# A change to a kernel

A Trainium2 kernel in raw Bass. Each change is traced through the code before it is run; then its result is given, and at the end why.

## The inputs

From the reference program:

~~~python
kernel_name = 'mk_vit_tower_d2_tok_img4096_r4_0674cf'
~~~

The reference program's inputs, by name, type and shape:

~~~text
x: float32 [16, 128, 64, 2]
L0_tok_log_dt: float32 [128]
L0_tok_B: float32 [128, 64, 2]
L0_tok_inv_A_real: float32 [128, 64]
L0_tok_A_imag: float32 [128, 64]
L0_attn_Wq: float32 [1024, 1024]
L0_attn_Wk: float32 [1024, 256]
L0_attn_Wv: float32 [1024, 256]
L0_attn_Wo: float32 [1024, 1024]
L0_ffn_route_w: float32 [8, 1024]
L0_ffn_A: float32 [8, 16, 1024]
L0_ffn_Bw: float32 [8, 1024, 16]
L1_ffn_W_base: float32 [1024, 1024]
L1_ffn_b_base: float32 [1024]
L1_ffn_enc0: float32 [32, 1024]
L1_ffn_enc1: float32 [8, 1024]
L1_ffn_coefs0: float32 [3, 1024, 32]
L1_ffn_coefs1: float32 [3, 1024, 8]
L1_ffn_mask0: bool [3, 1024, 32]
L1_ffn_mask1: bool [3, 1024, 8]
~~~

## The kernel

This version passes the check below. Parts that the changes do not touch are left out, as marked.

~~~python
import math
from contextlib import ExitStack
import numpy as np
import concourse.bass as bass
from concourse import mybir
DEBUG = None
FLAG_FROM = 0.0
F32 = mybir.dt.float32
F32R = mybir.dt.float32r
U32 = mybir.dt.uint32
U8 = mybir.dt.uint8
ALU = mybir.AluOpType
ACT = mybir.ActivationFunctionType
AX = mybir.AxisListType
P = 128
C, T, N = 16, 128, 64
L = 1024
KC = L // P
HEADS, KV, DH = 32, 8, 32
GRP = HEADS // KV
NQKV = L + 2 * KV * DH
# ... lines 22 to 27 left out
LB = 128
LA = L // LB
HC = 8
NCH = T // HC
def s4d_phase(nc, d, cst, s4d_out, weff_out, qbuf, wload):
    ctx = ExitStack()
    with ctx:
        sb = lambda name, shape, dt=F32: ctx.enter_context(nc.sbuf_tensor(name, shape, dt))
        sem = lambda name: ctx.enter_context(nc.semaphore(name))
        ident, iota_b, quarter, avec, qturn, rbig = (cst[name] for name in ("ident", "iota_b", "quarter", "avec", "qturn", "rbig"))
# ... lines 38 to 62 left out
        def q_pair(i):
            return Q[:, bass.ds(q_at(2 * i + 1), 2 * HC), :]
# ... lines 65 to 69 left out
        ps = ctx.enter_context(nc.psum_tensor("ps", [P, 8, 512], F32))
        B_W = 4
        NP = NCH // 2
        EARLY = 2
        d_co = sem("d_co"); d_ba = [sem("d_ba0"), sem("d_ba1")]; d_wb = [sem("d_wb0"), sem("d_wb1")]; d_ws = [sem("d_ws0"), sem("d_ws1")]
        s_c = sem("s_c"); s_mf = sem("s_mf"); s_ws = sem("s_ws"); s_ba = sem("s_ba"); s_wfe = sem("s_wfe"); s_wm = sem("s_wm"); s_we = sem("s_we")
        s_td = sem("s_td"); s_ang1 = sem("s_ang1"); s_rnd = sem("s_rnd"); s_dr = sem("s_dr")
        d_cst = sem("d_cst"); d_par = sem("d_par"); d_x = sem("d_x"); d_st = [sem("d_st0"), sem("d_st1")]
        s_dve = sem("s_dve"); s_exp1 = sem("s_exp1"); s_rate = sem("s_rate"); s_exp2 = sem("s_exp2")
        s_ang = sem("s_ang"); s_sin = sem("s_sin"); s_xs = sem("s_xs"); s_w = sem("s_w")
        s_tr = sem("s_tr"); s_ev = sem("s_ev"); s_turn = sem("s_turn"); s_qs = sem("s_qs"); s_a1 = sem("s_a1")
        s_dec = sem("s_dec"); s_qd = sem("s_qd"); s_g1 = sem("s_g1"); s_g2 = sem("s_g2"); s_g = sem("s_g"); s_mm = sem("s_mm")
        s_st = sem("s_st")
        NB_TR = 1 + C // 4 + C // 4 + LA // 4 + LA // 4
        with nc.Block() as block:
            @block.sync
            def _(sp):
                for name in cst:
                    sp.dma_start(cst[name][:, :], d[name]).then_inc(d_cst, 16)
# ... lines 89 to 99 left out
                def load_block(i, half):
                    cols = bass.ds(i * P, P)
                    sp.dma_start(wb[:, half, :, :], d["L1_ffn_W_base"][half * 512:half * 512 + 512, cols].rearrange("(k p) n -> p k n", p=P)).then_inc(d_wb[half], 16)
                    sp.dma_start(enc[0:R0, half, :], d["L1_ffn_enc0"][:, cols]).then_inc(d_wb[half], 16)
                    sp.dma_start(enc[R0:RR, half, :], d["L1_ffn_enc1"][:, cols]).then_inc(d_wb[half], 16)
                for half in range(2):
                    load_block(0, half)
                for k in range(2, KC):
                    sp.wait_ge(s_ba, k - 1)
                    sp.dma_start(basis[:, k % 2, :], d["basis"][k * P:(k + 1) * P, :]).then_inc(d_ba[k % 2], 16)
                def store_weights(dc, half):
                    sp.wait_ge(s_we, 2 * dc + half + 1)
                    sp.dma_start(weff_out[bass.ds(dc, 1), :, half * 512:half * 512 + 512].rearrange("o p n -> (o p) n"), wst[:, half, :]).then_inc(d_ws[half], 16)
                def next_block(dc, half):
                    sp.wait_ge(s_wm, 2 * dc + half + 1)
                    load_block(dc + 1, half)
                for dc in range(EARLY):
                    for half in range(2):
                        next_block(dc, half)
                        store_weights(dc, half)
                def store(i, weights, more, loads):
                    for par in range(2):
                        sp.wait_ge(s_st, 4 * i + 2 * par + 2)
                        dst = s4d_out[:, :, bass.ds((i * 2 + par) * HC, HC), :].rearrange("c a t b -> (c a) (t b)")
                        sp.dma_start(dst, ST[:, par, :]).then_inc(d_st[par], 16)
                        if weights:
                            store_weights(i + EARLY, par)
                        if more:
                            next_block(i + EARLY, par)
                    for k in loads:
                        wload(sp, k)
# ... lines 131 to 137 stand in the diff
                sp.wait_ge(d_st[1], 16 * NCH // 2)
            @block.vector
            def _(dve):
                n = [0]
                def link(ins):
                    n[0] += 1
                    ins.then_inc(s_dve, 1)
                    dve.wait_ge(s_dve, n[0])
                V = nc.vector
                dve.wait_ge(d_cst, 16 * len(cst))
                dve.wait_ge(d_par, 64)
                dve.wait_ge(s_exp1, 1)
                link(V.tensor_scalar(dtAr[:, :], Ar[:, :], dt[:, 0:1], -1.0, ALU.mult, ALU.mult))
                V.tensor_tensor(dec[:, :, :], dtAr[:, :].unsqueeze(1).to_broadcast([P, LA, N]),
                                avec[:, :].unsqueeze(2).to_broadcast([P, LA, N]), ALU.mult).then_inc(s_rate, 1)
                link(V.tensor_scalar(th[:, :], Aim[:, :], dt[:, 0:1], None, ALU.mult))
                link(V.tensor_scalar(th[:, :], th[:, :], 1.0 / (2 * math.pi), None, ALU.mult))
                link(V.tensor_scalar(u[:, :], th[:, :], ROUND, ROUND, ALU.add, ALU.subtract))
                link(V.tensor_tensor(th[:, :], th[:, :], u[:, :], ALU.subtract))
                for r in range(2):
                    V.tensor_copy(Td[:, 0, :, r], th[:, :])
                    last = V.tensor_copy(Td[:, 1, :, r], dtAr[:, :])
                last.then_inc(s_td, 1)
                link(V.tensor_scalar(t128[:, :], th[:, :], float(LB), None, ALU.mult))
                link(V.tensor_scalar(u[:, :], t128[:, :], ROUND, ROUND, ALU.add, ALU.subtract))
                link(V.tensor_tensor(t128[:, :], t128[:, :], u[:, :], ALU.subtract))
                link(V.tensor_scalar(u[:, :], t128[:, :], 1.0 / LB, None, ALU.mult))
                link(V.tensor_tensor(ang[:, 1, :, :], u[:, :].unsqueeze(1).to_broadcast([P, LA, N]),
                                     avec[:, :].unsqueeze(2).to_broadcast([P, LA, N]), ALU.mult))
# ... lines 167 to 220 left out
                with dve.Fori(1, NP) as i:
# ... lines 222 to 224 left out
                def mix(i):
                    for par in range(2):
# ... lines 227 to 229 left out
                        hs = bass.ds(k * HC, HC)
                        V.tensor_tensor(G[:, par, :, :, :], xT[:, hs, :].unsqueeze(3).to_broadcast([P, HC, C, LA]),
                                        W1T[:, hs, :].unsqueeze(2).to_broadcast([P, HC, C, LA]), ALU.mult).then_inc(s_g1, 1)
                        if isinstance(i, int) and i == 0 and par == 0:
                            dve.wait_ge(s_qs, NP)
                        dve.wait_ge(s_dec, k + 1)
                        V.tensor_copy(rnd[:, par:par + 1], rnd[:, 2:3])
                        V.tensor_tensor(Qd[:, par, :, :], Q[:, bass.ds(q_at(k), HC), :], Ed[:, par, :, :], ALU.mult).then_inc(s_qd, 1)
# ... lines 238 to 244 left out
            def _(pool):
# ... lines 246 to 248 left out
                def angles(i):
                    rate = TT[:, 0, bass.ds(i * HC, HC)].unsqueeze(2).to_broadcast([P, HC, LB])
                    G.tensor_tensor(Q[:, bass.ds(q_at(i), HC), :], iota, rate, ALU.mult).then_inc(s_a1, 1)
# ... lines 252 to 264 left out
                def exponents(i):
                    rate = TT[:, 1, bass.ds((i * 2 + 1) * HC, HC)].unsqueeze(2).to_broadcast([P, HC, LB])
                    G.tensor_tensor(Ed[:, 1, :, :], iota, rate, ALU.mult).then_inc(s_dr, 1)
                def mix(i, ahead):
                    for par in range(2):
# ... lines 270 to 272 left out
                        hs = bass.ds(k * HC, HC)
# ... lines 274 to 284 left out
            def _(pe):
                pe.wait_ge(d_cst, 16 * len(cst))
                bank = [0]
                def tr(srcs):
# ... lines 289 to 291 left out
                    for k, src in enumerate(srcs):
                        last = nc.tensor.transpose(ps[:, b, k * P:(k + 1) * P], src, ident[:, :])
# ... lines 294 to 298 left out
                for src in (X, XS):
                    for c in range(0, C, 4):
                        tr([src[:, c + k, :, :].rearrange("p n r -> p (n r)") for k in range(4)])
                pe.wait_ge(s_w, 1)
                for src in (W1, W2):
                    for a in range(0, LA, 4):
                        tr([src[:, a + k, :, :].rearrange("p n r -> p (n r)") for k in range(4)])
# ... lines 306 to 323 left out
                for dc in range(EARLY):
                    for half in range(2):
                        weights(dc, half)
                def mm(i, more):
                    for par in range(2):
# ... lines 329 to 339 left out
                        if more:
                            weights(i + EARLY, par)
                mm(0, True)
                with pe.Fori(1, KC - EARLY) as i:
                    mm(i, True)
                for i in range(KC - EARLY, NP):
                    mm(i, False)
            @block.scalar
            def _(act):
# ... lines 349 to 375 left out
                def decays(k):
                    for j in range(HC):
                        last = A(Ed[:, k % 2, j, :], iota_b[:, :], ACT.Exp, scale=TT[:, 1, bass.ds(k * HC + j, 1)])
# ... lines 379 to 389 left out
                with act.Fori(0, NP - EARLY) as i:
# ... lines 391 to 393 left out
                for dc in range(EARLY):
                    sines(NP - EARLY + dc)
                    evict_weights(dc, 0)
                    evict_weights(dc, 1)
                def next_decays(i, par):
                    if par:
                        act.wait_ge(s_dr, i)
                        A(Ed[:, 1, :, :], Ed[:, 1, :, :], ACT.Exp).then_inc(s_dec, 1)
                    else:
                        act.wait_ge(s_qd, 2 * i - 1)
                        decays(2 * i)
                def stage(i, ahead, weights):
                    for par in range(2):
                        if ahead:
                            next_decays(i + 1, par)
                        if not (isinstance(i, int) and i == 0):
                            act.wait_ge(d_st[par], 16 * i)
                        for q in range(HC // 4):
                            act.wait_ge(s_mm, 4 * i + 2 * par + q + 1)
                            A(ST[:, par, q * 512:(q + 1) * 512], ps[:, par * 2 + q, :], ACT.Copy).then_inc(s_st, 1)
                        if weights:
                            evict_weights(i + EARLY, par)
                stage(0, True, True)
                with act.Fori(1, KC - EARLY) as i:
                    stage(i, True, True)
                for i in range(KC - EARLY, NP):
                    stage(i, i < NP - 1, False)
def count(i, per, extra):
# ... lines 422 to 428 stand in the diff
        sem = lambda name: ctx.enter_context(nc.semaphore(name))
        ident, nhalf, eps = cst["ident"], cst["nhalf"], cst["eps"]
        h3 = HO[:, :].rearrange("p (c l) -> p c l", l=L)
        NG = HEADS // 4
# ... lines 433 to 439 stand in the diff
        qT = sb("qT", [P, 2, 4, T]); kT = sb("kT", [P, 2, 4, T])
        vnew = sb("vnew", [P, KV * DH]); Vhi = sb("Vhi", [P, KV * DH], F32R); Vlo = sb("Vlo", [P, KV * DH], F32R)
        mx = sb("mx", [P, 2, 4]); pr = sb("pr", [P, 2, 4, T]); phi = sb("phi", [P, 2, 4 * T], F32R); plo = sb("plo", [P, 2, 4 * T], F32R)
        rsum = sb("rsum", [P, 2, 4])
        ps = ctx.enter_context(nc.psum_tensor("ps1", [P, 8, 512], F32))
        B_R, B_Q, B_S, B_PT, B_PV = 0, 2, 4, 6, 7
        PV_BANK = [B_PV] * (NG - 2) + [B_S, B_S + 1]
        KVD = KV * DH
        SPLIT = (slice(0, 5), slice(5, KC))
        FREE = C - KC * NQKV // L
        d_c = sem("d_c"); d_h = sem("d_h")
        s_ln = sem("s_ln"); s_mv = sem("s_mv"); s_rs = sem("s_rs"); s_xn = sem("s_xn"); s_zero = sem("s_zero")
        s_tr = sem("s_tr1"); s_rev = sem("s_rev"); s_qkv = sem("s_qkv"); s_rp = sem("s_rp"); s_qk = sem("s_qk"); s_vn = sem("s_vn"); s_v = sem("s_v")
        s_tx = sem("s_tx"); s_txe = sem("s_txe"); s_xlo = sem("s_xlo")
        s_whi = sem("s_whi"); s_wlo = [sem("s_wlo0"), sem("s_wlo1")]
        s_sc = sem("s_sc"); s_msk = sem("s_msk"); s_mx = sem("s_mx"); s_nmx = sem("s_nmx"); s_exp = sem("s_exp"); s_rc = sem("s_rc"); s_pn = sem("s_pn"); s_pt = sem("s_pt")
        s_pte = sem("s_pte"); s_pv = sem("s_pv"); s_pve = sem("s_pve"); s_phi = sem("s_phi"); s_vhi = sem("s_vhi"); s_pvd = sem("s_pvd")
        def wait(eng, s, i, per, extra):
            if late_enough(i, per, extra):
                eng.wait_ge(s, count(i, per, extra))
        def by_head(x, m):
            return x.rearrange("p (jj gi e) -> p jj gi e", gi=4, e=DH) if m else x.rearrange("p (h e) -> p h e", e=DH)
        def rotated(m):
            if m == 0:
                return by_head(qk[:, 0:KVD], 0)
            return qk[:, KVD + (m - 1) * 512:KVD + m * 512].rearrange("p (gi jj e) -> p jj gi e", gi=4, e=DH)
        with nc.Block() as block:
            @block.sync
            def _(sp):
                def load(c):
                    sp.dma_start(h3[:, bass.ds(c, 1), :].rearrange("p o (a b) -> p (o a) b", b=LB),
                                 s4d_out[bass.ds(c, 1), :, :, :].rearrange("o a t b -> t (o a) b")).then_inc(d_h, 16)
                load(0)
                for t, name in ((mask, "mask"), (cosr, "cosr"), (sinr, "sinr")):
                    sp.dma_start(t[:, :], d[name]).then_inc(d_c, 16)
                with sp.Fori(1, FREE) as c:
                    sp.wait_ge(d_h, c * 16)
                    load(c)
                for j in range(2):
                    sp.wait_ge(s_wlo[j], 3)
                with sp.Fori(FREE, C) as c:
# ... lines 481 to 486 stand in the diff
                ops.tensor_tensor(wlo[:, k, n], wraw[:, k, n], whi[:, k, n].bitcast(F32), ALU.subtract).then_inc(s_wlo[j], 1)
            @block.gpsimd
            def _(pool):
                G = nc.gpsimd
                def norm(i):
                    pool.wait_ge(s_mv, i + 1)
                    G.tensor_tensor(ve[:, :], mv[:, 1:2], eps[:, :], ALU.add).then_inc(s_rs, 1)
                    pool.wait_ge(s_rs, i * 2 + 1)
                    G.tensor_tensor(rs[:, :], ve[:, :], nhalf[:, :], ALU.pow).then_inc(s_rs, 1)
                def rope(i, m):
                    pool.wait_ge(s_rp, i * 3 + m + 1)
                    out, b = rotated(m), by_head(rp[:, m % 2, 0:512 if m else KVD], m)
                    G.tensor_tensor(out, out, b, ALU.add).then_inc(s_qk, 1)
                def probabilities(i, g):
                    pool.wait_ge(s_rc, i * NG + g + 1)
                    tile = pr[:, g % 2, :, :]
                    G.tensor_tensor(tile, tile, rsum[:, g % 2, :].unsqueeze(2).to_broadcast([P, 4, T]), ALU.mult).then_inc(s_pn, 1)
                def body(i, first, second, ahead):
                    for s in range(1, NG + 1):
                        if ahead and s == 5:
                            norm(i + 1)
                        if second:
                            probabilities(i - 1, s - 1)
                        if first and s == 2:
                            rope(i, 0)
                        if first and s == 6:
                            rope(i, 1)
                    if first:
# ... lines 515 to 526 left out
            def _(dve):
                V = nc.vector
                def stats(i):
                    dve.wait_ge(d_h, (i + 1) * 16)
                    V.bn_stats(st[:, 0, :], h3[:, bass.ds(i, 1), 0:512])
                    V.bn_stats(st[:, 1, :], h3[:, bass.ds(i, 1), 512:1024]).then_inc(s_ln, 1)
# ... lines 533 to 535 left out
                def normalise(i):
                    dve.wait_ge(s_rs, i * 2 + 2)
                    wait(dve, s_tx, i, 2, 0)
                    V.tensor_scalar(xn[:, :], h3[:, bass.ds(i, 1), :], mv[:, 0:1], rs[:, 0:1], ALU.subtract, ALU.mult).then_inc(s_xn, 1)
                def rope(i, m):
                    if isinstance(i, int) and i == 0 and m == 0:
                        dve.wait_ge(d_c, 48)
                    dve.wait_ge(s_qkv, i * 3 + m + 1)
# ... lines 544 to 548 left out
                    src = ps[:, B_Q + m % 2, 0:w]
                    out = rotated(m)
                    shape = [P] + list(out.shape)[1:]
                    cos = cosr[:, :].unsqueeze(1)
                    V.tensor_tensor(out, by_head(src, m), (cos.unsqueeze(1) if m else cos).to_broadcast(shape), ALU.mult)
                    src, b = (x.rearrange("p (h e) -> p h e", e=DH) for x in (src, rp[:, m % 2, 0:w]))
                    for half in range(2):
                        other = slice((1 - half) * 16, (1 - half) * 16 + 16)
                        own = slice(half * 16, half * 16 + 16)
                        last = V.tensor_tensor(b[:, :, own], src[:, :, other],
                                               sinr[:, own].unsqueeze(1).to_broadcast([P, w // DH, 16]), ALU.mult)
                    last.then_inc(s_rp, 1)
                def low_x(i):
                    wait(dve, s_qkv, i, 3, 0)
# ... lines 563 to 573 left out
                def last_outputs(i):
                    dve.wait_ge(s_pv, i * NG + NG)
                    for jj in range(4):
                        rows = slice(32 * jj, 32 * jj + 32)
                        last = V.tensor_copy(h3[rows, bass.ds(i, 1), (NG - 1) * T:NG * T], ps[rows, PV_BANK[NG - 1], jj * T:(jj + 1) * T])
# ... lines 579 to 632 left out
            def _(pe):
# ... lines 634 to 653 left out
                def project(i, steps, split):
                    for step in steps:
# ... lines 656 to 667 left out
                        M(out, xhi[:, k, :], whi[:, k, n], start=(k == 0), stop=False)
                        M(out, xhi[:, k, :], wlo[:, k, n], start=False, stop=False)
                        last = M(out, xlo[:, k, :], whi[:, k, n], start=False, stop=(k == KC - 1))
                        if k == KC - 1:
                            last.then_inc(s_qkv, 1)
# ... lines 673 to 738 left out
            def _(act):
                A = nc.scalar.activation
                def evict_x(i):
                    wait(act, s_qkv, i, 3, 0)
# ... lines 743 to 745 left out
                def high_part(m):
                    for k in SPLIT:
                        n = slice(m * 512, m * 512 + 512)
                        A(whi[:, k, n], wraw[:, k, n], ACT.Copy).then_inc(s_whi, 1)
                def evict_qk(i, m):
                    act.wait_ge(s_tr, i * 3 + m + 1)
                    if m == 0:
                        wait(act, s_sc, i, NG, 0)
                        for jj in range(4):
                            rows = slice(32 * jj, 32 * jj + 32)
                            A(kT[rows, :, jj, :], ps[rows, B_R, 0:2 * T].rearrange("p (j t) -> p j t", t=T), ACT.Copy).then_inc(s_rev, 1)
# ... lines 757 to 769 left out
                def outputs(i, g):
                    act.wait_ge(s_pv, i * NG + g + 1)
                    for jj in range(4):
                        rows = slice(32 * jj, 32 * jj + 32)
                        last = A(h3[rows, bass.ds(i, 1), g * T:(g + 1) * T], ps[rows, PV_BANK[g], jj * T:(jj + 1) * T], ACT.Copy)
# ... lines 775 to 777 left out
                        for s in range(NG):
                            if s >= 4:
                                outputs(i - 1, s - 4)
                            if s >= 2:
                                evict_pT(i - 1, s - 2)
                            exps(i - 1, s)
                        outputs(i - 1, NG - 4)
                        evict_pT(i - 1, NG - 2)
                    if ahead:
                        evict_x(i + 1)
                    if second:
                        evict_pT(i - 1, NG - 1)
                        outputs(i - 1, NG - 3)
                    if first:
                        evict_qk(i, 0)
                        evict_qk(i, 1)
                    if second:
                        outputs(i - 1, NG - 2)
                    if first:
                        evict_qk(i, 2)
                act.wait_ge(d_w, 48 * KC)
                high_part(0)
                evict_x(0)
                high_part(1)
                high_part(2)
                act.wait_ge(s_zero, 1)
                body(0, True, False, True)
                body(1, True, True, True)
                with act.Fori(2, C - 1) as i:
# ... lines 807 to 813 stand in the diff
        sem = lambda name: ctx.enter_context(nc.semaphore(name))
        ident, eps, nhalf = cst["ident"], cst["eps"], cst["nhalf"]
        h3 = HO[:, :].rearrange("p (c l) -> p c l", l=L)
        EA = E + E * R
# ... lines 818 to 824 stand in the diff
        ra = sb("ra", [P, EA]); top = sb("top", [P, 8]); at = sb("at", [P, 8], U32); atf = sb("atf", [P, 1])
# ... lines 826 to 832 stand in the diff
        s_wht = sem("s_wht"); s_whe = sem("s_whe"); s_up = sem("s_up"); s_out = sem("s_out2")
        def wait(eng, s, i, per, extra):
            if late_enough(i, per, extra):
                eng.wait_ge(s, count(i, per, extra))
# ... lines 837 to 853 stand in the diff
                load(0)
                with sp.Fori(1, C) as c:
                    sp.wait_ge(s_res, c * 2)
                    load(c)
                sp.wait_ge(d_h, C * 16)
            def low_parts(eng, ops, j):
                for jh in range(2):
                    k = slice(4 * jh + 2 * j, 4 * jh + 2 * j + 2)
                    eng.wait_ge(s_whi, 2 * jh + j + 1)
                    ops.tensor_tensor(wlo[:, k, :], wo[:, k, :], whi[:, k, :].bitcast(F32), ALU.subtract).then_inc(s_wlo[j], 1)
            @block.gpsimd
            def _(pool):
                def own(i):
                    for part in range(2):
                        w = slice(part * 512, part * 512 + 512)
                        pool.wait_ge(s_ohi, i * 2 + part + 1)
                        nc.gpsimd.tensor_tensor(olo[:, w], h3[:, bass.ds(i, 1), w], ohi[:, w].bitcast(F32), ALU.subtract).then_inc(s_oc, 1)
                own(0)
                low_parts(pool, nc.gpsimd, 1)
                def body(i, ahead):
                    if ahead:
                        own(i + 1)
                    pool.wait_ge(s_mv, i + 1)
                    nc.gpsimd.tensor_tensor(ve[:, :], mv[:, 1:2], eps[:, :], ALU.add).then_inc(s_rs, 1)
                    pool.wait_ge(s_rs, i * 2 + 1)
                    nc.gpsimd.tensor_tensor(rs[:, :], ve[:, :], nhalf[:, :], ALU.pow).then_inc(s_rs, 1)
                with pool.Fori(0, C - 1) as i:
                    body(i, True)
                body(C - 1, False)
            @block.vector
            def _(dve):
                V = nc.vector
                low_parts(dve, V, 0)
                def residual(i, half):
                    w = slice(half * 512, half * 512 + 512)
                    if half == 0:
                        dve.wait_ge(d_h, i * 16 + 16)
# ... lines 891 to 893 left out
                    V.tensor_tensor(h3[:, bass.ds(i, 1), w], ps[:, B_O + half, :], h0[:, w], ALU.add).then_inc(s_res, 1)
                def stats(i):
                    dve.wait_ge(s_res, i * 2 + 2)
                    V.tensor_copy(nop[:, 1:2], eps[:, :])
                    for half in range(2):
                        last = V.bn_stats(st[:, half, :], h3[:, bass.ds(i, 1), half * 512:half * 512 + 512])
# ... lines 900 to 903 left out
                def normalise(i):
                    dve.wait_ge(s_rs, i * 2 + 2)
                    wait(dve, s_tn, i, 2, 0)
                    V.tensor_scalar(xn[:, :], h3[:, bass.ds(i, 1), :], mv[:, 0:1], rs[:, 0:1], ALU.subtract, ALU.mult).then_inc(s_xn, 1)
                def choose(i):
                    if isinstance(i, int) and i == 0:
                        dve.wait_ge(d_c, 16 * (3 + KC))
# ... lines 911 to 915 left out
                    V.max_index(at[:, :], top[:, :], ra[:, 0:E]).then_inc(s_top, 1)
                    dve.wait_ge(s_top, i * 4 + 2)
                    V.tensor_copy(atf[:, :], at[:, 0:1]).then_inc(s_top, 1)
# ... lines 919 to 923 left out
                def finish(i):
                    for half in range(2):
                        w = slice(half * 512, half * 512 + 512)
                        dve.wait_ge(s_up, i * 2 + half + 1)
                        o = h3[:, bass.ds(i, 1), w]
# ... lines 929 to 945 left out
            def _(pe):
                M = nc.tensor.matmul
                def adapters():
                    pe.wait_ge(d_c, 16 * (3 + KC))
# ... lines 950 to 958 left out
                def transposes(done, bank, src, half):
                    for k in range(4):
                        last = nc.tensor.transpose(ps[:, bank + half, k * P:(k + 1) * P], src[:, (4 * half + k) * P:(4 * half + k + 1) * P], ident[:, :])
                    last.then_inc(done, 1)
                def output(i, half, chunks, split):
                    for k in chunks:
# ... lines 965 to 971 left out
                        M(out, ohi[:, o], whi[:, k, n], start=(k == 0), stop=False)
                        M(out, ohi[:, o], wlo[:, k, n], start=False, stop=False)
                        last = M(out, olo[:, o], whi[:, k, n], start=False, stop=(k == KC - 1))
# ... lines 975 to 978 left out
                def body(i, first, second):
# ... lines 980 to 992 left out
                    if second:
                        pe.wait_ge(s_tne, i * 2)
                        wait(pe, s_rae, i, 1, -1)
                        for k in range(KC):
                            last = M(ps[:, B_RA, 0:EA], xT[:, k, :], adapt[:, k, :], start=(k == 0), stop=(k == KC - 1))
# ... lines 998 to 1006 left out
                    if second:
                        pe.wait_ge(s_whe, i)
                        for half in range(2):
                            M(ps[:, B_UP + half, :], whT[:, :], up[:, half * 512:half * 512 + 512], start=True, stop=True).then_inc(s_up, 1)
# ... lines 1011 to 1016 left out
            def _(act):
                A = nc.scalar.activation
                def own(i, part):
# ... lines 1020 to 1024 left out
                    A(ohi[:, w], h3[:, bass.ds(i, 1), w], ACT.Copy).then_inc(s_ohi, 1)
                own(0, 0)
                own(0, 1)
                for jh in range(2):
                    act.wait_ge(d_wo[jh], 64)
                    for k in (4 * jh, 4 * jh + 2):
                        A(whi[:, k:k + 2, :], wo[:, k:k + 2, :], ACT.Copy).then_inc(s_whi, 1)
                for n in range(2 * KC):
                    k, bank = n % KC, 4 + n % 4
                    act.wait_ge(s_str, n + 1)
                    if n < KC:
                        A(adapt[:, k, :], ps[:, bank, 0:EA], ACT.Copy).then_inc(s_sev, 1)
                    else:
                        A(up[:, k * P:(k + 1) * P], ps[:, bank, 0:P], ACT.Copy).then_inc(s_sev, 1)
# ... lines 1039 to 1067 left out
def correlation_phase(nc, d, cst, HO, vals, idxs, means, rstds, prefetch):
    ctx = ExitStack()
    with ctx:
        sb = lambda name, shape, dt=F32: ctx.enter_context(nc.sbuf_tensor(name, shape, dt))
        sem = lambda name: ctx.enter_context(nc.semaphore(name))
        ident, eps, nhalf = cst["ident"], cst["eps"], cst["nhalf"]
        h3 = HO[:, :].rearrange("p (c l) -> p c l", l=L)
# ... lines 1075 to 1084 left out
        ps = ctx.enter_context(nc.psum_tensor("ps4", [P, 8, 512], F32))
        B_T, B_F, B_E, B_O = 0, 2, 6, 7
        d_c = sem("d_c4")
        s_ln = sem("s_ln4"); s_mv = sem("s_mv4"); s_rs = sem("s_rs4"); s_y = sem("s_y4"); s_keep = sem("s_keep"); s_ev = sem("s_ev4")
        s_fe = sem("s_fe"); s_od = sem("s_od"); s_fo = sem("s_fo"); s_t = sem("s_t4"); s_te = sem("s_te4"); s_f = sem("s_f4"); s_sq = sem("s_sq")
        s_pw = sem("s_pw"); s_inv = sem("s_inv"); s_even = sem("s_even"); s_corr = sem("s_corr"); s_mid = sem("s_mid"); s_max = sem("s_max"); s_idx = sem("s_idx")
        s_kv = sem("s_kv"); s_sq0 = sem("s_sq0")
# ... lines 1092 to 1097 left out
        with nc.Block() as block:
            @block.sync
            def _(sp):
                for t, name in ((fwd, "fwd"), (signs, "signs"), (nyq, "nyq"), (invE, "invE"), (invX, "invX"), (invO, "invO")):
                    sp.dma_start(t[tuple([slice(None)] * len(t.shape))], d[name]).then_inc(d_c, 16)
                prefetch(sp)
            @block.gpsimd
            def _(pool):
                G = nc.gpsimd
                def norm(t):
# ... lines 1108 to 1112 left out
                    G.tensor_copy(rstds[:, bass.ds(t, 1)], rs[:, :])
                    G.tensor_copy(means[:, bass.ds(t, 1)], mv[:, 0:1]).then_inc(s_keep, 1)
# ... lines 1115 to 1148 left out
            def _(dve):
                V = nc.vector
                def stats(t):
                    wait(dve, s_keep, t, 1, 0)
                    V.tensor_copy(nop[:, 1:2], eps[:, :])
                    for half in range(2):
                        last = V.bn_stats(st[:, half, :], h3[:, bass.ds(t, 1), half * 512:half * 512 + 512])
# ... lines 1156 to 1159 left out
                def fold_tile(t, k):
                    dve.wait_ge(s_rs, t * 2 + 2)
                    wait(dve, s_od, t, 1, 0)
                    V.tensor_scalar(y[:, :], h3[:, bass.ds(t, 1), :], mv[:, 0:1], rs[:, 0:1], ALU.subtract, ALU.mult).then_inc(s_y, 1)
# ... lines 1164 to 1197 left out
            def _(pe):
# ... lines 1199 to 1208 left out
                def forward(g, j):
# ... lines 1210 to 1214 left out
                    for part in range(2):
                        wait(pe, s_sq, g, 8, 2 * j + part - 3)
                        out = ps[:, B_F + 2 * (j % 2) + part, :]
                        src = 2 * odd + part
                        M(out, fwd[:, src, 0, cols], src_T[:, 2 * src, :], start=True, stop=False)
# ... lines 1220 to 1224 left out
                        last = M(out, fwd[:, src, 1, cols], src_T[:, 2 * src + 1, :], start=False, stop=True)
# ... lines 1226 to 1240 left out
                pe.wait_ge(d_c, 96)
# ... lines 1242 to 1279 left out
def shift_phase(nc, d, cst, HO, vals, idxs, means, rstds, scale, shift, weff, d_weff, whi, wlo):
    ctx = ExitStack()
    with ctx:
        sb = lambda name, shape, dt=F32: ctx.enter_context(nc.sbuf_tensor(name, shape, dt))
        sem = lambda name: ctx.enter_context(nc.semaphore(name))
        ident = cst["ident"]
        h3 = HO[:, :].rearrange("p (c l) -> p c l", l=L)
# ... lines 1287 to 1292 left out
        ps = ctx.enter_context(nc.psum_tensor("ps5", [P, 512], F32))
        s = sem("s_chain5"); s_d = sem("s_diff"); s_e = sem("s_exp5"); s_f = sem("s_flag"); s_ft = sem("s_flagT"); s_r = sem("s_roll"); s_hi = sem("s_hi5")
        with nc.Block() as block:
            @block.scalar
            def _(act):
# ... lines 1298 to 1300 left out
                for k in range(0, KC, 2):
                    nc.scalar.activation(whi[:, k:k + 2, :], weff[:, k:k + 2, :], ACT.Copy).then_inc(s_hi, 1)
            @block.gpsimd
            def _(pool):
                for k in range(0, KC // 2, 2):
                    pool.wait_ge(s_hi, k // 2 + 1)
                    nc.gpsimd.tensor_tensor(wlo[:, k:k + 2, :], weff[:, k:k + 2, :], whi[:, k:k + 2, :].bitcast(F32), ALU.subtract)
# ... lines 1308 to 1312 left out
            def _(dve):
# ... lines 1314 to 1358 left out
                with dve.If(general > 0):
# ... lines 1360 to 1375 left out
                    with dve.Fori(0, C) as t:
                        tile = h3[:, bass.ds(t, 1), :]
                        at = t * per_tile + base
                        after(at)
                        V.tensor_scalar(y[:, :], tile, means[:, bass.ds(t, 1)], rstds[:, bass.ds(t, 1)], ALU.subtract, ALU.mult).then_inc(s_r, 1)
                        with dve.Fori(0, 2 * NV) as q:
                            here = at + 1 + q * per_shift
                            after(here)
                            V.tensor_copy(ra[:, :], y[:, :]).then_inc(s_r, 1)
                            for k in range(10):
                                sh = 1 << k
                                bit = bits[:, bass.ds(t, 1), bass.ds(q, 1), k]
                                nbit = nbits[:, bass.ds(t, 1), bass.ds(q, 1), k]
# ... lines 1389 to 1394 left out
                            V.scalar_tensor_tensor(tile, ra[:, :], wv[:, bass.ds(t, 1), bass.ds(q, 1)], tile, ALU.mult, ALU.add).then_inc(s_r, 1)
                    V.memset(scale[:, :], 1.0)
                    V.memset(shift[:, :], 0.0)
def output_phase(nc, d, cst, HO, scale, shift, work, whi, wlo, out):
    ctx = ExitStack()
    with ctx:
        sb = lambda name, shape, dt=F32: ctx.enter_context(nc.sbuf_tensor(name, shape, dt))
        sem = lambda name: ctx.enter_context(nc.semaphore(name))
        ident, eps, nhalf = cst["ident"], cst["eps"], cst["nhalf"]
        h2 = HO[:, :].rearrange("p (c l) -> p c l", l=L)
# ... lines 1405 to 1409 left out
        ps = ctx.enter_context(nc.psum_tensor("ps7", [P, 8, 512], F32))
        d_b = sem("d_b7"); d_out = [sem("d_out0"), sem("d_out1")]
        s_h = sem("s_h7"); s_ln = sem("s_ln7"); s_mv = sem("s_mv7"); s_rs = sem("s_rs7"); s_xn = sem("s_xn7"); s_hb = sem("s_hb7")
        s_t = sem("s_t7"); s_te = sem("s_te7"); s_lo = sem("s_lo7"); s_wlo = sem("s_wlo7"); s_mm = sem("s_mm7"); s_o = sem("s_o7")
# ... lines 1414 to 1416 left out
        NP = C // 2
# ... lines 1418 to 1422 left out
        with nc.Block() as block:
            @block.sync
            def _(sp):
                sp.dma_start(bias[:, :], d["L1_ffn_b_base"].rearrange("(a n) -> a n", a=1).to_broadcast([P, L])).then_inc(d_b, 16)
                def store(i):
                    for p in range(2):
                        sp.wait_ge(s_o, i * 4 + 2 * p + 2)
                        sp.dma_start(out[bass.ds(i * 2 + p, 1), :, :].rearrange("o t l -> t (o l)"), o[:, p, :]).then_inc(d_out[p], 16)
                with sp.Fori(0, NP) as i:
                    store(i)
                for p in range(2):
                    sp.wait_ge(d_out[p], 16 * NP)
            @block.gpsimd
            def _(pool):
# ... lines 1437 to 1447 left out
                pairs(pool, body, NP - 1)
            @block.vector
            def _(dve):
                V = nc.vector
                def norm(i, p):
                    wait(dve, s_hb, i, 2, p - 1)
                    V.tensor_scalar(h3[:, p, :], h2[:, bass.ds(i * 2 + p, 1), :], scale[:, bass.ds(i * 2 + p, 1)], shift[:, bass.ds(i * 2 + p, 1)],
# ... lines 1455 to 1466 left out
                def low_part(k):
                    V.tensor_tensor(wlo[:, k:k + 2, :], work[:, k:k + 2, :], whi[:, k:k + 2, :].bitcast(F32), ALU.subtract).then_inc(s_wlo, 1)
# ... lines 1469 to 1484 left out
                def body(i):
# ... lines 1486 to 1493 left out
                    if isinstance(i, int) and i == NP:
                        add(NP - 1, 0)
                        add(NP - 1, 1)
# ... lines 1497 to 1503 left out
                with dve.Fori(2, NP) as i:
                    body(i)
                body(NP)
            @block.tensor
            def _(pe):
# ... lines 1509 to 1517 left out
                def product(i, p, half):
# ... lines 1519 to 1521 left out
                    for k in range(KC):
# ... lines 1523 to 1525 left out
                        M(sums, xhi[:, p, k, :], whi[:, k, n], start=(k == 0), stop=False)
                        M(sums, xhi[:, p, k, :], wlo[:, k, n], start=False, stop=False)
                        last = M(sums, xlo[:, p, k, :], whi[:, k, n], start=False, stop=(k == KC - 1))
# ... lines 1529 to 1539 left out
                with pe.Fori(1, NP - 1) as i:
                    body(i, True)
                body(NP - 1, False)
            @block.scalar
            def _(act):
# ... lines 1545 to 1550 left out
                pairs(act, body, NP - 1)
# ... lines 1552 to 1574 left out
    m = np.arange(K2)[None, :].astype(np.int64)
    turn = 2 * math.pi / L
    fwd = np.stack([np.cos(turn * (2 * n * m % L)), np.sin(turn * (2 * n * m % L)),
                    np.cos(turn * (n * (2 * m + 1) % L)), np.sin(turn * ((n + 1) * (2 * m + 1) % L))])
    fwd[1, 0, :] = 0.0
    fwd[1, 0, 0] = 1.0
    c["fwd"] = np.ascontiguousarray(fwd.reshape(4, 2, P, K2).transpose(2, 0, 1, 3)).astype(np.float32)
    c["signs"] = ((-1.0) ** np.arange(K2))[None, :].astype(np.float32)
    c["nyq"] = np.ascontiguousarray(((-1.0) ** np.arange(K2)).reshape(2, P, 1).transpose(1, 0, 2)).astype(np.float32)
    lag = np.arange(K2 + 1)[None, :].astype(np.int64)
    m = np.arange(K2)[:, None].astype(np.int64)
    inv_e = 2.0 / L * np.cos(turn * (2 * m * lag % L))
    inv_e[0] /= 2
    inv_o = 2.0 / L * np.cos(turn * ((2 * m + 1) * lag[:, :K2] % L))
    c["invE"] = np.ascontiguousarray(inv_e.reshape(2, P, K2 + 1).transpose(1, 0, 2)).astype(np.float32)
    c["invO"] = np.ascontiguousarray(inv_o.reshape(2, P, K2).transpose(1, 0, 2)).astype(np.float32)
    c["invX"] = np.where(lag % 2 == 1, -2.0 / L, 0.0).astype(np.float32)
    k = np.arange(L)[:, None].astype(np.int64)
    o = np.arange(L)[None, :].astype(np.int64)
    f = (k + 1) // 2
    basis = np.where(k % 2 == 1, np.cos(turn * (f * o % L)), np.sin(turn * (f * o % L))) * math.sqrt(2.0 / L)
    basis[0] = 1 / math.sqrt(L)
    basis[L - 1] = (-1.0) ** np.arange(L) / math.sqrt(L)
    c["basis"] = basis.astype(np.float32)
    return c
def build(nc, d, out, s4d_out, weff_out):
    ctx = ExitStack()
    with ctx:
        sb = lambda name, shape, dt=F32: ctx.enter_context(nc.sbuf_tensor(name, shape, dt))
# ... lines 1604 to 1623 stand in the diff
        work = sb("work", [P, KC, L])
        def prefetch(sp):
            sp.dma_start(work[:, :, :], weff_out.rearrange("k p n -> p k n")).then_inc(d_weff, 16)
        correlation_phase(nc, d, cst, H, vals, idxs, means, rstds, prefetch)
        whi, wlo = sb("weffhi", [P, KC, L], F32R), sb("wefflo", [P, KC, L], F32R)
        shift_phase(nc, d, cst, H, vals, idxs, means, rstds, scale, shift, work, d_weff, whi, wlo)
        output_phase(nc, d, cst, H, scale, shift, work, whi, wlo, out)
        if DEBUG in ("B1", "B2"):
            with nc.semaphore("dbg") as dbg, nc.Block() as block:
                @block.sync
                def _(sp):
                    sp.dma_start(out.rearrange("c t l -> t c l"), H[:, :].rearrange("p (c l) -> p c l", l=L)).then_inc(dbg, 16)
                    sp.wait_ge(dbg, 16)
            return
def kernel(**inputs):
    import concourse.bacc as _bacc
    from concourse import mybir as _mybir
    from concourse.bass_utils import run_bass_kernel_spmd as _run
    nc = _bacc.Bacc("TRN2", target_bir_lowering=False, num_devices=1)
    arrays, aps = {}, {}
    for name, a in list(inputs.items()) + list(constants().items()):
        a = np.ascontiguousarray(a)
        arrays[f"in_{name}"] = a
        aps[name] = nc.dram_tensor(f"in_{name}", a.shape, _mybir.dt.from_np(a.dtype), kind="ExternalInput").ap()
    kind = "ExternalOutput" if DEBUG == "A" else "Internal"
    s4d_out = nc.dram_tensor("s4d_out", [C, LA, T, LB], F32, kind=kind).ap()
    out = nc.dram_tensor("out", [C, T, L], F32, kind="ExternalOutput").ap()
    weff_out = nc.dram_tensor("weff_out", [KC, P, L], F32, kind="Internal").ap()
    build(nc, aps, out, s4d_out, weff_out)
    r = _run(nc, [arrays], core_ids=[0])
    return r.results[0]["out"]
~~~

## The check

Each version is built for the chip and then run in the instruction-level simulator with its race detector on. The run must end, and the outputs must be finite and agree with the reference within bounds. A version can fail by a data race, a semaphore race, a deadlock, NaN or inf, wrong values, a read of memory that it has not written, or a refusal by the build. The simulator fills memory that was never written with NaN and refuses most reads of bytes that still belong to an earlier tile. The race detector takes semaphore waits and drains, with what follows from them, as order. Queue order serves between TensorE's matmuls and transposes, except in the row-tile case below; on another engine it does not order a compute instruction's write after an earlier compute instruction's read, whatever the distance. It also counts as data races, when nothing orders them, two engines on one PSUM bank and 32-partition quadrant, reads included; two matmuls from different row tiles of one tiling mode into one bank and quadrant; and two Pool instructions in which different Q7 cores both read or both write the same 16 partitions, the cores being counted from each operand's start partition. A wait on an engine's compute instruction covers its earlier compute instructions. Most reads of SBUF or PSUM bytes last written under another tensor's name are refused, padding included.

## Change 1, to the kernel above

~~~diff
--- before.py
+++ after.py
@@ -131,7 +131,7 @@
                 with sp.Fori(0, KC - 1 - EARLY) as i:
                     store(i, True, True, [i])
                 for i in range(KC - 1 - EARLY, NP):
-                    store(i, i + EARLY < KC, False, {NP - 3: [NP - 3, NP - 2], NP - 2: [NP - 1], NP - 1: []}[i])
+                    store(i, i + EARLY < KC, False, {NP - 3: [NP - 3, NP - 2], NP - 2: [NP - 1], NP - 1: []}.get(i, [i]))
                 for half in range(2):
                     sp.wait_ge(d_ws[half], 16 * KC)
                 sp.wait_ge(d_st[0], 16 * NP)
@@ -422,7 +422,7 @@
     return i * per + extra
 def late_enough(i, per, extra):
     return not isinstance(i, int) or i * per + extra > 0
-def attention_phase(nc, d, cst, s4d_out, HO, wraw, d_w):
+def attention_phase(nc, d, cst, s4d_out, HO, wraw, d_w, whi, load_wo):
     ctx = ExitStack()
     with ctx:
         sb = lambda name, shape, dt=F32: ctx.enter_context(nc.sbuf_tensor(name, shape, dt))
@@ -433,7 +433,8 @@
         SCALE = 1.0 / math.sqrt(DH)
         mask = sb("mask", [P, T])
         cosr = sb("cosr", [P, DH]); sinr = sb("sinr", [P, DH])
-        whi = sb("whi", [P, KC, NQKV], F32R); wlo = sb("wlo", [P, KC, NQKV], F32R)
+        rest = sb("rest", [P, KC * (NQKV - L)])
+        wlo = sb("wlo", [P, KC, NQKV], F32R)
         xn = sb("xn", [P, L]); xhi = sb("xhi", [P, KC, T], F32R); xlo = sb("xlo", [P, KC, T], F32R)
         st = sb("st", [P, 2, 6]); mv = sb("mv", [P, 2]); ve = sb("ve", [P, 1]); rs = sb("rs", [P, 1]); nop = sb("nop1", [P, 4])
         rp = sb("rp", [P, 2, 512]); qk = sb("qk", [P, L + KV * DH])
@@ -481,6 +482,8 @@
                     sp.wait_ge(d_h, c * 16)
                     load(c)
                 sp.wait_ge(d_h, C * 16)
+                sp.wait_ge(s_qkv, 3 * C)
+                load_wo(sp)
             def low_part(eng, ops, j, m):
                 k, n = SPLIT[j], slice(m * 512, m * 512 + 512)
                 eng.wait_ge(s_whi, 2 * m + j + 1)
@@ -807,7 +810,7 @@
                     body(i, True, True, True)
                 body(C - 1, True, True, False)
                 body(C, False, True, False)
-def lora_phase(nc, d, cst, s4d_out, HO, adapt, up):
+def lora_phase(nc, d, cst, s4d_out, HO, adapt, up, wo, d_wo):
     ctx = ExitStack()
     with ctx:
         sb = lambda name, shape, dt=F32: ctx.enter_context(nc.sbuf_tensor(name, shape, dt))
@@ -818,7 +821,7 @@
         down = sb("down", [P, L]); route = sb("route", [E, L]); upr = sb("upr", [P, KC, E, R])
         iota8 = sb("iota8", [P, E])
         h0 = sb("h0", [P, L])
-        wo = sb("wo", [P, KC, L]); whi = sb("wohi", [P, KC, L], F32R); wlo = sb("wolo", [P, KC, L], F32R)
+        whi = sb("wohi", [P, KC, L], F32R); wlo = sb("wolo", [P, KC, L], F32R)
         ohi = sb("ohi", [P, L], F32R); olo = sb("olo", [P, L], F32R)
         xn = sb("xn2", [P, L]); xT = sb("xT2", [P, KC, T])
         st = sb("st2", [P, 2, 6]); mv = sb("mv2", [P, 2]); ve = sb("ve3", [P, 1]); rs = sb("rs2", [P, 1]); nop = sb("nop2", [P, 4])
@@ -826,7 +829,7 @@
         rw = sb("rw", [P, E]); wh = sb("wh", [P, E, R]); whT = sb("whT", [P, T])
         ps = ctx.enter_context(nc.psum_tensor("ps2", [P, 8, 512], F32))
         B_O, B_TN, B_UP, B_RA, B_WH = 2, 4, 4, 6, 7
-        d_c = sem("d_c2"); d_wo = [sem("d_wo0"), sem("d_wo1")]; d_h = sem("d_h2")
+        d_c = sem("d_c2");  d_h = sem("d_h2")
         s_str = sem("s_str"); s_sev = sem("s_sev"); s_whi = sem("s_wohi"); s_wlo = [sem("s_wolo0"), sem("s_wolo1")]; s_ohi = sem("s_ohi"); s_half = sem("s_half")
         s_oc = sem("s_oc"); s_to = sem("s_to"); s_toe = sem("s_toe"); s_tn = sem("s_tn"); s_tne = sem("s_tne"); s_wo = sem("s_wo"); s_res = sem("s_res"); s_ln = sem("s_ln2"); s_mv = sem("s_mv2")
         s_rs = sem("s_rs2"); s_xn = sem("s_xn2"); s_ra = sem("s_ra"); s_rae = sem("s_rae"); s_top = sem("s_top"); s_wh = sem("s_wh")
@@ -837,17 +840,11 @@
         with nc.Block() as block:
             @block.sync
             def _(sp):
-                src = d["L0_attn_Wo"].rearrange("(jh jj gi e) n -> jj e jh gi n", jh=2, jj=4, gi=4)
-                def load_wo(jh):
-                    for jj in range(4):
-                        sp.dma_start(wo[32 * jj:32 * jj + 32, 4 * jh:4 * jh + 4, :], src[jj, :, jh, :, :]).then_inc(d_wo[jh], 16)
-                load_wo(0)
                 sp.dma_start(down[:, :], d["L0_ffn_A"].rearrange("e r n -> (e r) n")).then_inc(d_c, 16)
                 sp.dma_start(route[:, :], d["L0_ffn_route_w"]).then_inc(d_c, 16)
                 sp.dma_start(iota8[:, :], d["iota_b"][:, 0:E]).then_inc(d_c, 16)
                 for k in range(KC):
                     sp.dma_start(upr[:, k, :, :], d["L0_ffn_Bw"][:, k * P:(k + 1) * P, :].rearrange("e o r -> o e r")).then_inc(d_c, 16)
-                load_wo(1)
                 def load(c):
                     sp.dma_start(h0[:, :].rearrange("p (a b) -> p a b", b=LB),
                                  s4d_out[bass.ds(c, 1), :, :, :].rearrange("o a t b -> t (o a) b")).then_inc(d_h, 16)
@@ -1604,20 +1601,29 @@
         cst = {"ident": sb("ident", [P, P]), "iota_b": sb("iota_b", [P, LB]), "quarter": sb("quarter", [P, 1]), "avec": sb("avec", [P, LA]),
                "eps": sb("eps", [P, 1]), "qturn": sb("qturn", [P, 1]), "rbig": sb("rbig", [P, 1]), "nhalf": sb("nhalf", [P, 1])}
         H = sb("H", [P, C * L])
-        with nc.semaphore("d_w") as d_w:
-            wraw = H[:, C * L - KC * NQKV:].rearrange("p (k n) -> p k n", n=NQKV)
-            def wload(sp, i):
-                at = 0
-                for name in ("L0_attn_Wk", "L0_attn_Wv", "L0_attn_Wq"):
-                    w = d[name].shape[1]
-                    sp.dma_start(wraw[:, bass.ds(KC - 1 - i, 1), at:at + w].rearrange("p o n -> p (o n)"), d[name][bass.ds((KC - 1 - i) * P, P), :]).then_inc(d_w, 16)
-                    at += w
-            s4d_phase(nc, d, cst, s4d_out, weff_out, H, wload)
-            attention_phase(nc, d, cst, s4d_out, H, wraw, d_w)
+        d_w = ctx.enter_context(nc.semaphore("d_w"))
+        d_wo = [ctx.enter_context(nc.semaphore(f"d_wo{j}")) for j in range(2)]
+        wraw = H[:, C * L - KC * NQKV:].rearrange("p (k n) -> p k n", n=NQKV)
+        def wload(sp, i):
+            at = 0
+            for name in ("L0_attn_Wk", "L0_attn_Wv", "L0_attn_Wq"):
+                w = d[name].shape[1]
+                sp.dma_start(wraw[:, bass.ds(KC - 1 - i, 1), at:at + w].rearrange("p o n -> p (o n)"), d[name][bass.ds((KC - 1 - i) * P, P), :]).then_inc(d_w, 16)
+                at += w
+        s4d_phase(nc, d, cst, s4d_out, weff_out, H, wload)
         with ExitStack() as wctx:
+            with nc.sbuf_tensor("whi", [P, KC, NQKV], F32R) as whi:
+                pass
+            wo = wctx.enter_context(nc.sbuf_tensor("wo", [P, KC, L], F32))
+            def load_wo(sp):
+                src = d["L0_attn_Wo"].rearrange("(jh jj gi e) n -> jj e jh gi n", jh=2, jj=4, gi=4)
+                for jh in range(2):
+                    for jj in range(4):
+                        sp.dma_start(wo[32 * jj:32 * jj + 32, 4 * jh:4 * jh + 4, :], src[jj, :, jh, :, :]).then_inc(d_wo[jh], 16)
+            attention_phase(nc, d, cst, s4d_out, H, wraw, d_w, whi, load_wo)
             adapt = wctx.enter_context(nc.sbuf_tensor("adapt", [P, KC, E + E * R], F32))
             up = wctx.enter_context(nc.sbuf_tensor("up", [P, L], F32))
-            lora_phase(nc, d, cst, s4d_out, H, adapt, up)
+            lora_phase(nc, d, cst, s4d_out, H, adapt, up, wo, d_wo)
         vals, idxs = sb("vals", [P, C, 8]), sb("idxs", [P, C, 8])
         means, rstds, scale, shift = (sb(name, [P, C]) for name in ("means", "rstds", "scale", "shift"))
         d_weff = ctx.enter_context(nc.semaphore("d_weff"))
~~~

### Trace

1. Hunks in order.
 - SP tail in `s4d_phase`: a dict lookup becomes `.get(i, [i])`; touches `wload` and `d_w`.
 - `attention_phase` signature gains `whi, load_wo`.
 - Attention tiles: `whi` leaves the phase; `rest` [P, 8*512] arrives after `mask`, `cosr`, `sinr`.
 - Attention SP: adds a wait `s_qkv` >= 3*C, then `load_wo(sp)`.
 - `lora_phase`: signature gains `wo, d_wo`; the tile `wo` and the semaphores `d_wo` leave; `load_wo(0)` and `load_wo(1)` leave its SP block.
 - `build`: `d_w` and `d_wo` become long-lived; `whi` is opened and closed at once; then `wo` is opened, and attention runs inside `wctx`.

2. Lookup. T = 128 and HC = 8 give NCH = 16 and NP = 8; KC = 8 and EARLY = 2. The Python loop runs i = 5, 6, 7, and the dict keys are NP-3 = 5, 6, 7. The default is never used. Loads: the Fori gives 0..4, i = 5 gives 5 and 6, i = 6 gives 7. That is eight chunks of three DMAs, 24*16 = 384 = 48*KC, which is what `act.wait_ge(d_w, 48 * KC)` expects. Unchanged.

3. Semaphores. `d_wo` gets four increments of 16 per `jh`, so 64 each, matching `act.wait_ge(d_wo[jh], 64)`. Both are used for the first time in attention. `d_c` in lora keeps 3+KC DMAs, and its waits read 16*(3+KC). No count changes. Longer lifetimes add only a few semaphores.

4. Does `load_wo` overwrite `whi` while it is still in use? `wo` is 8*1024*4 = 32768 bytes per partition, and `whi` is 8*1536*4 = 49152. `whi` was released before `wo` was allocated, so `wo` takes the place where `whi` began. SP waits `s_qkv` >= 3*16 = 48. PE increments once per (i, m) on the last matmul of the group, at `k == KC - 1`; three per tile over 16 tiles makes 48. A wait on that PE instruction covers PE's earlier reads of `whi`. The other readers are the low parts, which increment `s_wlo`; SP itself waits `s_wlo[j]` >= 3 for both j before the Fori over FREE..C. The ACT writes of `whi` are covered through `s_whi`, which the low parts wait for. So the DMA into `wo` is ordered after every use of `whi`. This overlap is closed.

5. Does lora see `wo` intact? It is read as `wo[:, k, :]` by ACT after `d_wo` and by `low_parts` after `s_whi`. The name is the same `wo`, the writers are the eight DMAs, and their rows 32*jj and chunks 4*jh cover all 128 partitions and all 8 chunks. `adapt`, `up` and the lora tiles are allocated after `wo` in the still-open context. No tile sits on it.

6. What covers the upper 16384 bytes of `whi`, from 32768 to 49152 counted from its start? The intent visible in the diff is `rest` = 8*512*4 = 16384 bytes, exactly the remainder, and nothing in the printed lines uses it. Its position decides. The new order inside attention is:
 `mask = sb("mask", [P, T])`, then `cosr`, `sinr`, then `rest`, then `wlo`.
 The printed lines from the signature to `mask` hold no earlier `sb` call.

7. Offsets counted from the start of `wo`, with tensors placed one after another:
 - `wo` 0..32768
 - `mask` 128*4 = 512 bytes, 32768..33280
 - `cosr` 32*4 = 128 bytes, 33280..33408
 - `sinr` 33408..33536
 - `rest` 33536..49920

 The span 32768..33536 belongs to `whi`. Float 8192 is 5*1536 + 512, so `whi[:, 5, 512:640]` shares bytes with `mask`, `whi[:, 5, 640:672]` with `cosr` and `whi[:, 5, 672:704]` with `sinr`. Padding of the small tiles would shift the edges, but `mask` still begins right behind `wo`. Allocation from the other end gives the same kind of overlap, since the three tables would still lie next to `wo` and inside the 49152 bytes.

8. Are those bytes of `whi` really used? `high_part(1)` sets n = 512..1024 and loops `for k in SPLIT`, with SPLIT[1] = slice(5, 8). `A(whi[:, k, n], wraw[:, k, n], ACT.Copy)` therefore writes `whi[:, 5, 512:1024]`, including all 192 shared floats. The matmuls `M(out, xhi[:, k, :], whi[:, k, n], ...)` read them for every tile.

9. Could a wait order the table DMAs against that ACT write? SP issues `load(0)` (`d_h`), then three DMAs `sp.dma_start(t[:, :], d[name]).then_inc(d_c, 16)`. The printed waiter on `d_c` is DVE in `rope`, at i = 0 and m = 0: `dve.wait_ge(d_c, 48)`, followed by its wait on `s_qkv`. ACT's chain is `act.wait_ge(d_w, 48 * KC)`, `high_part(0)`, `evict_x(0)`, `high_part(1)`. `d_w` was filled by the previous phase. Whatever `evict_x(0)` waits for in its left-out lines, the x transposes rest on `d_h` through `stats`, and `d_h` counts `load` only. `load(0)` is issued before the table DMAs, so `d_h` >= 16, which is what `stats(0)` waits for, says nothing about them. DVE's `d_c` wait sits in its rope work, which comes with the QKV product and so needs `whi` first. Nothing orders DMA write of `mask` against ACT write of `whi[:, 5, 512:640]`.

10. Consequences beyond the ordering. If the tables land first, ACT overwrites them with weights, and `mask`, `cosr`, `sinr` are then read as bytes last written under the name `whi`; that read would be refused. If they land later, the weights are spoiled and the read of `whi` is refused. Both refusals come at later reads than the two conflicting writes, the second of which is the ACT copy in the likely timing.

11. Space: `wo` plus `rest` equals the old `whi`, 49152 bytes, so attention does not grow. Lora holds the same tiles in another order. No refusal is seen there.

12. Weighing: `load_wo` is correctly fenced and its counts agree. The placement of `rest` after the three tables leaves the tables inside the live `whi`, on every schedule. The first event met is the pair of unordered writes, the SP table DMAs and ACT's `high_part(1)`, which the race detector would report ahead of the refused read. The forecast is a data race, with the refused read as the alternative.

Verdict before the run: it fails with a data race (chance of passing: 5 in 100).

### Result

The version failed with a data race.

~~~text
RaceCondition: Single-core race (core 0)
WRITE(whi) without proper synchronization with prior op WRITE(mask) that updates d_c to 16, but this WRITE only waited on d_c >= 0. The prior op is SDMA packets on HWDGE queue of SP (qSPDynamicHW) engines 0,1,2,3,4,5,6,7,8,9,10,11,12,13,14,15 (#138 on engine 0).
Prior Instruction I-1201 :  SP DMACopy out=[dt.float32@mask_set:[[128, 128], [1, 128]]] in=[dt.float32@in_mask_set:[[128, 128], [1, 128]]] queue=qSPDynamicHW mode=Copy oob_is_err=True cce_op=AluOpType.bypass single_packet=False ant_dge_precooked=True  update:S[d_c]+=16
Current Instruction I-2916 : ACT Activation out=[dt.float32r@whi_set+8192:[[12288, 128], [1536, 3], [1, 512]]] in=[dt.float32@H_set+12288:[[16384, 128], [1536, 3], [1, 512]], 0, 1, 0] func=ActivationFunctionType.Copy  update:S[s_whi]++1
~~~

## Trying a fix

Steps 7 to 9 found it: I-1201 loads `mask` and raises `d_c` to 16, while ACT's I-2916 writes `whi` from element 8192, waiting only on `d_c` >= 0. `rest` must fill the tail of `whi` before any live tile, so it belongs ahead of `mask`.

~~~diff
--- before.py
+++ after.py
@@ -432,7 +432,7 @@
         NG = HEADS // 4
         SCALE = 1.0 / math.sqrt(DH)
+        rest = sb("rest", [P, KC * (NQKV - L)])
         mask = sb("mask", [P, T])
         cosr = sb("cosr", [P, DH]); sinr = sb("sinr", [P, DH])
-        rest = sb("rest", [P, KC * (NQKV - L)])
         wlo = sb("wlo", [P, KC, NQKV], F32R)
         xn = sb("xn", [P, L]); xhi = sb("xhi", [P, KC, T], F32R); xlo = sb("xlo", [P, KC, T], F32R)
~~~

With `rest` first, `wo` and `rest` span 32768 + 16384 = 49152 bytes, exactly `whi`, and `mask` begins behind it. Nothing writes `rest`. The space total and all counts stay as they were. The early `wo` load could have hidden a second race, but the waits on `s_wlo` and on `s_qkv` >= 48 order it after the uses of `whi`. The remaining risk is in left-out lines and in how the allocator places tiles. Chance of passing: 90 in 100.

The patched version passed the check.

The run confirms that, with `rest` ahead of `mask`, the whole change passes the check, the early `wo` load included; the patched version was not run on a chip. The patch cures the fault by placement alone and adds no wait. It gives up no overlap and no part of the change. The pass does not prove each hunk of the change alone.

## Why change 1 failed

Two writes to the same bytes need an order between them, and being under different tile names does not supply it. The message reports that missing order. A wait between the two writes alone would not have mended this version, since the tables and the weights are both still read after both writes; they need separate bytes. A chip would be harmed: the tables and the weights share bytes, so whichever lands later destroys the other. Before the change, `whi` was a tile of the phase with its own space, held open beside `mask`, `cosr` and `sinr`.

The trace in hindsight. Steps 6 to 9 decided it, and they hold: the order of allocation, the shared floats, and the missing wait of ACT on `d_c`. The message names the pair of step 9.

Step 10 leaves the order of the two writes as likely; the run shows it, the DMA prior and ACT current. Step 9 rested partly on the left-out lines of `evict_x`; the message settles that no `d_c` wait reached ACT.

Step 7 assumed tensors placed one after another. The message agrees with it for `mask`, though it does not print the address of `mask`, and the pass of the patched version fits the same layout. The refused reads of step 10 were never reached; the patched version has no such overlap. The `load_wo` fence of step 4 stands unchanged in the patched version, which passed.

To carry over. When a tile is released early so that others reuse its bytes while it is still live, lay out the following allocations in order. Each tile on the old tile's bytes must have its writes ordered after the old tile's users, or its own last use ordered before the old tile's first write. Any other tile must lie off those bytes, here behind the filler.
